# A change to a kernel

A Trainium2 kernel in Tile for eight cores. Each change is traced through the code before it is run; then its result is given, and at the end why.

## The inputs

From the reference program:

~~~python
kernel_name = 'mk_seq_preln_d1_jaxref_r8_c1e600'
_drawn_inputs = setup_float32
def setup_float32(seed: int=0):
    np.random.seed(seed)
    _w = jnp.asarray
    def _L0_attn_setup():
        import jax, jax.numpy as jnp
        import numpy as np
        import math
        N_HEADS = 16
        def _rope_tables(seq_len, head_dim):
            pos = jnp.arange(seq_len, dtype=jnp.float32)
            freqs = jnp.exp(jnp.arange(0, head_dim, 2, dtype=jnp.float32) * (-math.log(10000.0) / head_dim))
            angles = pos[:, None] * freqs[None, :]
            cos_emb = jnp.zeros((seq_len, head_dim), jnp.float32).at[:, 0::2].set(jnp.cos(angles))
            sin_emb = jnp.zeros((seq_len, head_dim), jnp.float32).at[:, 1::2].set(jnp.sin(angles))
            return (cos_emb, sin_emb)
        key = jax.random.key(0)
        ks = jax.random.split(key, 5)
        B, S, D = (2, 256, 128)
        scale = 1.0 / math.sqrt(D)
        return {'x': jax.random.normal(ks[0], (B, S, D), jnp.float32), 'Wq': jax.random.normal(ks[1], (D, D), jnp.float32) * scale, 'Wk': jax.random.normal(ks[2], (D, D), jnp.float32) * scale, 'Wv': jax.random.normal(ks[3], (D, D), jnp.float32) * scale, 'Wo': jax.random.normal(ks[4], (D, D), jnp.float32) * scale}
    _L0_attn_in = _L0_attn_setup()
    def _L0_ffn_setup():
        import jax, jax.numpy as jnp
        import numpy as np
        B, S, H, F, E = (4, 256, 128, 512, 8)
        key = jax.random.key(0)
        ks = jax.random.split(key, 8)
        s = 1.0 / np.sqrt(H)
        sf = 1.0 / np.sqrt(F)
        return {'x': jax.random.normal(ks[0], (B, S, H), jnp.float32), 'wr': jax.random.uniform(ks[1], (H, E), jnp.float32, -s, s), 'br': jax.random.uniform(ks[2], (E,), jnp.float32, -s, s), 'w1': jax.random.uniform(ks[3], (E, H, F), jnp.float32, -s, s), 'b1': jax.random.uniform(ks[4], (E, F), jnp.float32, -s, s), 'w2': jax.random.uniform(ks[5], (E, F, H), jnp.float32, -sf, sf), 'b2': jax.random.uniform(ks[6], (E, H), jnp.float32, -sf, sf)}
    _L0_ffn_in = _L0_ffn_setup()
    _d = {'L0_attn_x': _L0_attn_in['x'], 'L0_attn_Wq': _L0_attn_in['Wq'], 'L0_attn_Wk': _L0_attn_in['Wk'], 'L0_attn_Wv': _L0_attn_in['Wv'], 'L0_attn_Wo': _L0_attn_in['Wo'], 'L0_ffn_wr': _L0_ffn_in['wr'], 'L0_ffn_br': _L0_ffn_in['br'], 'L0_ffn_w1': _L0_ffn_in['w1'], 'L0_ffn_b1': _L0_ffn_in['b1'], 'L0_ffn_w2': _L0_ffn_in['w2'], 'L0_ffn_b2': _L0_ffn_in['b2']}
    _x0 = _d['L0_attn_x']
    _d['L0_attn_x'] = jax.random.normal(jax.random.fold_in(jax.random.key(0), 1), (4, 1024, 128), dtype=_x0.dtype)
    del _x0
    return _d
def setup_float32(seed=0):
    import zlib
    import numpy as np
    out = dict(_drawn_inputs(seed))
    spreads = {}
    factors = {'L0_ffn_b1': 3.119}
    for name, (base, spread) in spreads.items():
        noise = np.random.default_rng([zlib.crc32(name.encode()), seed]).standard_normal(out[name].shape)
        drawn = base * np.exp(spread * noise) if base else spread * noise
        out[name] = jnp.asarray(drawn.astype(out[name].dtype))
    for name, factor in factors.items():
        out[name] = (out[name] * factor).astype(out[name].dtype)
    return out
def setup_inputs():
    return {k: jnp.asarray(v).astype(jnp.bfloat16) for k, v in setup_float32(0).items()}
~~~

## The kernel

This version passes the check below. Lines that stand in the diff are not repeated here, as marked.

~~~python
import math
import ml_dtypes
import numpy as np
import concourse.bass as bass
from concourse import mybir
DT = mybir.dt
# ... lines 7 to 17 stand in the diff
    return {P + "x": (("core_a", "core_b"), None, None)}
def _tables():
    pos = np.arange(S, dtype=np.float64)
    fr = np.exp(np.arange(0, HD, 2, dtype=np.float64) * (-math.log(10000.0) / HD))
    ang = pos[:, None] * fr[None, :]
    t = np.zeros((2, 128, 512), np.float64)
    for half in range(2):
        for q in range(NT):
            tok = half * 512 + np.arange(128) * NT + q
            cols = q * 128 + np.arange(128)
            for j in range(4):
                for i in range(4):
                    t[half, 32 * j + 2 * i, cols] = np.cos(ang[tok, i])
                    t[half, 32 * j + 2 * i + 1, cols] = -np.sin(ang[tok, i])
                t[half, 32 * j + 8, cols] = 1.0
    sel = np.zeros((128, 512), np.float32)
    for h in range(H):
        g, j = divmod(h, 4)
        for r in range(8):
            sel[h * 8 + 2 * (r // 2), g * 128 + 32 * j + r] = 1.0
    ident = np.eye(128, dtype=np.float32)
    cb = np.concatenate([sel, ident], 1).astype(ml_dtypes.bfloat16)
    bcol = np.zeros((128, 1), np.float32)
    for j in range(4):
        bcol[32 * j + 8] = 1.0
    iota = np.tile(np.arange(8, dtype=np.float32)[None], (128, 1))
    cf = np.concatenate([bcol, iota, ident], 1).astype(np.float32)
    return t.astype(np.float16), cb, cf
def kernel(tc, ins, outs):
    nc = tc.nc
    tab_np, cb_np, cf_np = _tables()
    tab_d = nc.inline_tensor(tab_np, name="rope_tab")
    cb_d = nc.inline_tensor(cb_np, name="const_bf")
# ... lines 51 to 64 stand in the diff
        cb = kp.tile([128, 640], BF, name="cb")
# ... lines 66 to 194 stand in the diff
                n = len(grp)
# ... lines 196 to 364 stand in the diff
~~~

## The check

Each version is built for the chip and then run in the instruction-level simulator with its race detector on. The run must end, and the outputs must be finite and agree with the reference within bounds. A version can fail by a data race, a semaphore race, a deadlock, NaN or inf, wrong values, a read of memory that it has not written, or a refusal by the build. The simulator fills memory that was never written with NaN and refuses most reads of bytes that still belong to an earlier tile. Tile gives a tile its slot at its first write; tiles of one tag take their slots in the order in which the code first writes them, while other ready work may be reordered; a deadlock over slots is found when the kernel is built.

## Change 1, to the kernel above

~~~diff
--- before.py
+++ after.py
@@ -7,11 +7,11 @@
 A = mybir.AluOpType
 AF = mybir.ActivationFunctionType
 AX = mybir.AxisListType.X
+ENG = mybir.EngineType
 BF, F32, F16 = DT.bfloat16, DT.float32, DT.float16
 S, D, H, HD, E, F = 1024, 128, 16, 8, 8, 512
 EPS = 1e-5
 NT = 4
-QB = 256
 P = "L0_attn_"
 G = "L0_ffn_"
 def input_shard_spec():
@@ -51,14 +51,27 @@
     cf_d = nc.inline_tensor(cf_np, name="const_f32")
     x_d = ins[P + "x"]
     out = outs[0]
+    V = nc.vector
     with (
         tc.sbuf_pool(name="keep", bufs=1) as kp,
         tc.sbuf_pool(name="work", bufs=2) as wp,
-        tc.sbuf_pool(name="pexp", bufs=6) as ep,
+        tc.sbuf_pool(name="pexp", bufs=4) as ep,
         tc.psum_pool(name="psc", bufs=2) as psc,
         tc.psum_pool(name="ppv", bufs=1) as ppv,
         tc.psum_pool(name="pms", bufs=1) as pms,
     ):
+        msb = pms.tile([128, 2, 256], F32, name="msb")
+        turn = [0]
+        def ms(shape, dt):
+            turn[0] ^= 1
+            ap = msb[: shape[0], turn[0], :]
+            if dt == BF:
+                ap = ap.bitcast(BF)
+            n = int(np.prod(shape[1:]))
+            ap = ap[:, :n]
+            if len(shape) == 3:
+                ap = ap.rearrange("p (a b) -> p a b", b=shape[2])
+            return ap
         half = nc.sync.partition_id() % 2
         xo = kp.tile([128, 8, 128], BF, name="xo")
         tab = kp.tile([128, 2, 512], F16, name="tab")
@@ -66,129 +79,177 @@
         cf = kp.tile([128, 137], F32, name="cf")
         wqk = kp.tile([128, 2, 128], BF, name="wqk")
         wvo = kp.tile([128, 2, 128], BF, name="wvo")
-        xr = x_d[0].rearrange("(h p q) d -> h p q d", h=2, q=NT)
-        hs = [half, 1 - half]
-        for s in range(2):
-            nc.sync.dma_start(out=xo[:, 4 * s : 4 * s + 4, :], in_=xr[bass.ds(hs[s], 1)].squeeze(0))
-        nc.scalar.dma_start(out=cb[:], in_=cb_d[:, :])
-        nc.scalar.dma_start(out=wqk[:, 0, :], in_=ins[P + "Wq"][:, :])
-        nc.scalar.dma_start(out=wqk[:, 1, :], in_=ins[P + "Wk"][:, :])
-        for s in range(2):
-            nc.sync.dma_start(out=tab[:, s, :], in_=tab_d[bass.ds(hs[s], 1)].squeeze(0))
-        nc.scalar.dma_start(out=wvo[:, 0, :], in_=ins[P + "Wv"][:, :])
-        nc.scalar.dma_start(out=wvo[:, 1, :], in_=ins[P + "Wo"][:, :])
-        nc.scalar.dma_start(out=cf[:], in_=cf_d[:, :])
-        sel, ident = cb[:, 0:512], cb[:, 512:640]
-        bcol, iota8, identf = cf[:, 0:1], cf[:, 1:9], cf[:, 9:137]
         w1 = kp.tile([128, E, F], BF, name="w1")
         w2 = kp.tile([128, 4, E, 128], BF, name="w2")
         wr = kp.tile([128, E], BF, name="wr")
         br = kp.tile([1, E], BF, name="br")
         b1 = kp.tile([E, F], BF, name="b1")
-        b2 = kp.tile([1, E * 128], BF, name="b2")
-        nc.sync.dma_start(out=wr[:], in_=ins[G + "wr"][:, :])
-        nc.sync.dma_start(out=br[:], in_=ins[G + "br"][:].unsqueeze(0))
-        nc.sync.dma_start(out=b1[:], in_=ins[G + "b1"][:, :])
-        nc.sync.dma_start(out=b2[:], in_=ins[G + "b2"][:, :].flatten().unsqueeze(0))
-        nc.sync.dma_start(out=w1[:], in_=ins[G + "w1"][:, :, :].rearrange("e h f -> h e f"))
-        w2r = ins[G + "w2"][:, :, :].rearrange("e (c f) h -> c f e h", c=4)
-        for c in range(4):
-            nc.sync.dma_start(out=w2[:, c], in_=w2r[c])
-        vsp = kp.tile([128, 8, H, 32], BF, name="vsp")
-        nc.gpsimd.memset(vsp[:], 0.0)
-        nc.gpsimd.memset(vsp[:, :, :, 8:9], 1.0)
+        b2 = kp.tile([E, 128], BF, name="b2")
+        xr = x_d[0].rearrange("(h p q) d -> h p q d", h=2, q=NT)
+        hs = [half, 1 - half]
+        sel, ident = cb[:, 0:512], cb[:, 512:640]
+        bcol, iota8, identf = cf[:, 0:1], cf[:, 1:9], cf[:, 9:137]
+        with tc.manual_schedule(engines={ENG.SP}):
+            for s in range(2):
+                nc.sync.dma_start(out=xo[:, 4 * s : 4 * s + 4, :], in_=xr[bass.ds(hs[s], 1)].squeeze(0))
+            for s in range(2):
+                nc.sync.dma_start(out=tab[:, s, :], in_=tab_d[bass.ds(hs[s], 1)].squeeze(0))
+            nc.sync.dma_start(out=cf[:], in_=cf_d[:, :])
+            nc.sync.dma_start(out=wvo[:, 1, :], in_=ins[P + "Wo"][:, :])
+            nc.sync.dma_start(out=wr[:], in_=ins[G + "wr"][:, :])
+            nc.sync.dma_start(out=br[:], in_=ins[G + "br"][:].unsqueeze(0))
+            nc.sync.dma_start(out=b1[:], in_=ins[G + "b1"][:, :])
+            nc.sync.dma_start(out=b2[:], in_=ins[G + "b2"][:, :])
+            nc.sync.dma_start(out=w1[:], in_=ins[G + "w1"][:, :, :].rearrange("e h f -> h e f"))
+            w2r = ins[G + "w2"][:, :, :].rearrange("e (c f) h -> c f e h", c=4)
+            for c in range(4):
+                nc.sync.dma_start(out=w2[:, c], in_=w2r[c])
         epsc = kp.tile([128, 1], F32, name="epsc")
         nc.gpsimd.memset(epsc[:], EPS)
-        mhalf = kp.tile([128, 2], F32, name="mhalf")
+        scr = kp.tile([128, 1], F32, name="scr")
+        vsp = kp.tile([128, 8, H, 9], BF, name="vsp")
+        nc.gpsimd.memset(vsp[:], 1.0)
+        mhalf = kp.tile([128, 4], F32, name="mhalf")
         nc.gpsimd.memset(mhalf[:], -0.5)
         ones_f = kp.tile([1, 128], F32, name="ones_f")
         nc.gpsimd.memset(ones_f[:], 1.0)
-        ones_b = kp.tile([1, 128], BF, name="ones_b")
-        nc.gpsimd.memset(ones_b[:], 1.0)
-        wts = kp.tile([128, 2, 512], BF, name="wts")
-        for m in range(2):
-            pw = psc.tile([128, 3, 512], F32, name="sc")
-            nc.tensor.matmul(pw[:, 0, :], lhsT=wqk[:, m, :], rhs=sel, start=True, stop=True)
-            nc.scalar.activation(wts[:, m, :], pw[:, 0, :], AF.Copy)
-        wvoT = kp.tile([128, 2, 128], BF, name="wvoT")
-        pw = ppv.tile([128, 2, 128], F32, name="pv")
-        for m in range(2):
-            nc.tensor.matmul(pw[:, m, :], lhsT=wvo[:, m, :], rhs=ident, start=True, stop=True)
-        nc.scalar.activation(wvoT[:], pw[:], AF.Copy)
-        wrf = kp.tile([128, E], F32, name="wrf")
-        nc.gpsimd.tensor_copy(wrf[:], wr[:])
-        brf = kp.tile([1, E], F32, name="brf")
-        nc.gpsimd.tensor_copy(brf[:], br[:])
         xnT = kp.tile([128, 8, 128], BF, name="xnT")
-        for s in range(2):
-            st = wp.tile([128, 4, 6], F32, name="st")
-            for q in range(4):
-                nc.vector.bn_stats(st[:, q, :], xo[:, 4 * s + q, :])
-            m2 = wp.tile([128, 4], F32, name="m2")
-            d2 = wp.tile([128, 4], F32, name="d2")
-            v2 = wp.tile([128, 4], F32, name="v2")
-            nc.vector.tensor_tensor(d2[:], st[:, :, 1], st[:, :, 4], A.subtract)
-            nc.vector.tensor_tensor(v2[:], st[:, :, 2], st[:, :, 5], A.add)
-            nc.vector.tensor_tensor(d2[:], d2[:], d2[:], A.mult)
-            nc.vector.scalar_tensor_tensor(v2[:], d2[:], 32.0, v2[:], A.mult, A.add)
-            sd = wp.tile([128, 4], F32, name="sd")
-            nc.scalar.activation(sd[:], v2[:], AF.Sqrt, scale=1.0 / 128, bias=epsc[:])
-            nc.vector.tensor_tensor(m2[:], st[:, :, 1], st[:, :, 4], A.add)
-            nc.vector.tensor_scalar(m2[:], m2[:], 0.5, None, A.mult)
-            rs = wp.tile([128, 4], F32, name="rs")
-            nc.vector.reciprocal(rs[:], sd[:])
-            xn = wp.tile([128, 4, 128], BF, name="xn")
-            for q in range(4):
-                nc.vector.tensor_scalar(
-                    xn[:, q, :], xo[:, 4 * s + q, :], m2[:, q : q + 1], rs[:, q : q + 1], A.subtract, A.mult
-                )
-            pt = psc.tile([128, 4, 128], BF, name="sc")
-            for q in range(4):
-                nc.tensor.transpose(pt[:, q, :], xn[:, q, :], ident)
-            nc.scalar.activation(xnT[:, 4 * s : 4 * s + 4, :], pt[:], AF.Copy)
+        xnTf = xnT[:].rearrange("p q t -> p (q t)")
         ksp = kp.tile([128, 4, 1024], BF, name="ksp")
         qsp = kp.tile([128, 4, 512], BF, name="qsp")
-        def proj_qk(g):
-            for m, s in ((0, 0), (1, 0), (1, 1)):
-                pp = pms.tile([128, 512], F32, name="ms")
-                nc.tensor.matmul(
-                    pp[:],
-                    lhsT=wts[:, m, g * 128 : g * 128 + 128],
-                    rhs=xnT[:, 4 * s : 4 * s + 4, :].rearrange("p q t -> p (q t)"),
-                    start=True,
-                    stop=True,
+        wts = kp.tile([128, 2, 512], BF, name="wts")
+        wvoT = kp.tile([128, 2, 128], BF, name="wvoT")
+        wrf = kp.tile([128, E], F32, name="wrf")
+        brf = kp.tile([1, E], F32, name="brf")
+        def rope(m, g, src, s, c0, n):
+            if m == 0:
+                V.tensor_tensor(qsp[:, g, c0 : c0 + n], src, tab[:, 0, c0 : c0 + n], A.mult)
+            else:
+                V.scalar_tensor_tensor(
+                    ksp[:, g, s * 512 + c0 : s * 512 + c0 + n], src, bcol, tab[:, s, c0 : c0 + n], A.add, A.mult
                 )
-                if m == 0:
-                    nc.vector.tensor_tensor(qsp[:, g, :], pp[:], tab[:, 0, :], A.mult)
-                else:
-                    nc.vector.scalar_tensor_tensor(
-                        ksp[:, g, s * 512 : s * 512 + 512], pp[:], bcol, tab[:, s, :], A.add, A.mult
-                    )
-        def proj_v():
-            for s in range(2):
-                pp = pms.tile([128, 4, 128], F32, name="ms")
+        def proj(m, g, dst, s, c0, n):
+            nc.tensor.matmul(
+                dst,
+                lhsT=wts[:, m, g * 128 : g * 128 + 128],
+                rhs=xnTf[:, s * 512 + c0 : s * 512 + c0 + n],
+                start=True,
+                stop=True,
+            )
+        with tc.manual_schedule(engines={ENG.PE, ENG.Activation}):
+            nc.scalar.dma_start(out=wqk[:, 0, :], in_=ins[P + "Wq"][:, :])
+            nc.scalar.dma_start(out=cb[:], in_=cb_d[:, :])
+            nc.scalar.dma_start(out=wqk[:, 1, :], in_=ins[P + "Wk"][:, :])
+            nc.scalar.dma_start(out=wvo[:, 0, :], in_=ins[P + "Wv"][:, :])
+            nc.scalar.activation(scr[:], epsc[:], AF.Sqrt)
+            pw = psc.tile([128, 3, 512], F32, name="sc")
+            for m in range(2):
+                nc.tensor.matmul(pw[:, m, :], lhsT=wqk[:, m, :], rhs=sel, start=True, stop=True)
+                nc.scalar.activation(wts[:, m, :], pw[:, m, :], AF.Copy)
+            nc.tensor.matmul(pw[:, 2, 0:128], lhsT=wvo[:, 0, :], rhs=ident, start=True, stop=True)
+            st = kp.tile([128, 8, 6], F32, name="st")
+            m2 = kp.tile([128, 8], F32, name="m2")
+            d2 = kp.tile([128, 8], F32, name="d2")
+            v2 = kp.tile([128, 8], F32, name="v2")
+            rs = kp.tile([128, 8], F32, name="rs")
+            nb = kp.tile([128, 4], F32, name="nb")
+            xn = kp.tile([128, 8, 128], BF, name="xn")
+            def stats(s):
+                r = slice(4 * s, 4 * s + 4)
                 for q in range(4):
-                    nc.tensor.matmul(pp[:, q, :], lhsT=xnT[:, 4 * s + q, :], rhs=wvoT[:, 0, :], start=True, stop=True)
-                nc.vector.tensor_copy(
-                    vsp[:, 4 * s : 4 * s + 4, :, 0:8], pp[:].rearrange("p q (h r) -> p q h r", r=8)
-                )
-        proj_qk(0)
-        proj_v()
-        ctxq = {}
-        def attention(b):
-            ctxq[b] = wp.tile([128, 2, 128], BF, name="ctxq")
-            units = [(g, m, j) for g in range(4) for m in range(4) for j in range(4)]
-            groups = [units[i : i + 3] for i in range(0, len(units), 3)]
-            state = {}
+                    V.bn_stats(st[:, 4 * s + q, :], xo[:, 4 * s + q, :])
+                V.tensor_tensor(d2[:, r], st[:, r, 1], st[:, r, 4], A.subtract)
+                V.tensor_tensor(v2[:, r], st[:, r, 2], st[:, r, 5], A.add)
+                V.tensor_tensor(d2[:, r], d2[:, r], d2[:, r], A.mult)
+                V.scalar_tensor_tensor(v2[:, r], d2[:, r], 32.0, v2[:, r], A.mult, A.add)
+                V.tensor_tensor(m2[:, r], st[:, r, 1], st[:, r, 4], A.add)
+                V.tensor_scalar(m2[:, r], m2[:, r], 0.5, None, A.mult)
+            def norm(q, eng):
+                eng.tensor_scalar(xn[:, q, :], xo[:, q, :], m2[:, q : q + 1], rs[:, q : q + 1], A.subtract, A.mult)
+            stats(0)
+            sd = kp.tile([128, 4], F32, name="sd")
+            nc.scalar.activation(sd[:], v2[:, 0:4], AF.Sqrt, scale=1.0 / 128, bias=epsc[:])
+            nc.scalar.activation(scr[:], epsc[:], AF.Exp)
+            V.reciprocal(rs[:, 0:4], sd[:])
+            pt = ms([128, 4, 128], BF)
+            for q in range(4):
+                norm(q, V)
+                nc.tensor.transpose(pt[:, q, :], xn[:, q, :], ident)
+            V.tensor_copy(xnT[:, 0:2, :], pt[:, 0:2, :])
+            nc.scalar.activation(xnT[:, 2:4, :], pt[:, 2:4, :], AF.Copy)
+            pj = psc.tile([128, 3, 512], F32, name="sc")
+            proj(0, 0, pj[:, 1, 0:128], 0, 0, 128)
+            proj(1, 0, pj[:, 0, :], 0, 0, 512)
+            proj(0, 1, pj[:, 1, 128:256], 0, 0, 128)
+            proj(1, 1, pj[:, 2, :], 0, 0, 512)
+            rope(0, 0, pj[:, 1, 0:128], 0, 0, 128)
+            rope(1, 0, pj[:, 0, :], 0, 0, 512)
+            rope(0, 1, pj[:, 1, 128:256], 0, 0, 128)
+            rope(1, 1, pj[:, 2, :], 0, 0, 512)
+            nc.scalar.activation(wvoT[:, 0, :], pw[:, 2, 0:128], AF.Copy)
+            def pre_steps():
+                stats(1)
+                ve = wp.tile([128, 4], F32, name="ve4")
+                V.tensor_scalar(ve[:], v2[:, 4:8], 1.0 / 128, EPS, A.mult, A.add)
+                nc.gpsimd.tensor_tensor(rs[:, 4:8], ve[:], mhalf[:], A.pow)
+                def vproj(s):
+                    for hh in range(2):
+                        pp = ms([128, 2, 128], F32)
+                        for q in range(2):
+                            k = 4 * s + 2 * hh + q
+                            nc.tensor.matmul(pp[:, q, :], lhsT=xnT[:, k, :], rhs=wvoT[:, 0, :], start=True, stop=True)
+                        V.tensor_copy(
+                            vsp[:, 4 * s + 2 * hh : 4 * s + 2 * hh + 2, :, 0:8],
+                            pp.rearrange("p q (h r) -> p q h r", r=8),
+                        )
+                vproj(0)
+                for q in range(4, 8):
+                    norm(q, V)
+                yield
+                pt = ms([128, 4, 128], BF)
+                for q in range(4):
+                    nc.tensor.transpose(pt[:, q, :], xn[:, 4 + q, :], ident)
+                V.tensor_copy(xnT[:, 4:8, :], pt)
+                for g in range(2):
+                    for c in range(2):
+                        pp = ms([128, 256], F32)
+                        proj(1, g, pp, 1, c * 256, 256)
+                        rope(1, g, pp, 1, c * 256, 256)
+                yield
+                vproj(1)
+                yield
+                for g in (2, 3):
+                    pp = ms([128, 128], F32)
+                    proj(0, g, pp, 0, 0, 128)
+                    rope(0, g, pp, 0, 0, 128)
+                    for s in range(2):
+                        for c in range(2):
+                            pp = ms([128, 256], F32)
+                            proj(1, g, pp, s, c * 256, 256)
+                            rope(1, g, pp, s, c * 256, 256)
+                        yield
+                pp = ms([128, 128], F32)
+                nc.tensor.matmul(pp, lhsT=wvo[:, 1, :], rhs=ident, start=True, stop=True)
+                V.tensor_copy(wvoT[:, 1, :], pp)
+                nc.gpsimd.tensor_copy(wrf[:], wr[:])
+                nc.gpsimd.tensor_copy(brf[:], br[:])
+                for g in range(4):
+                    for c0, n in ((128, 128), (256, 256)):
+                        pp = ms([128, n], F32)
+                        proj(0, g, pp, 0, c0, n)
+                        rope(0, g, pp, 0, c0, n)
+                    yield
+            pvt = {}
+            ctxq = [kp.tile([128, 128], BF, name=f"ctxq{b}") for b in range(4)]
             def qk(grp):
                 sc = psc.tile([128, 3, 512], F32, name="sc")
-                for a in range(2):
-                    for u, (g, m, j) in enumerate(grp):
-                        kt = 2 * m + a
+                for a in range(4):
+                    for u, (b, g, m, j) in enumerate(grp):
+                        kt = 4 * m + a
                         nc.tensor.matmul(
-                            sc[:, u, a * 256 : a * 256 + 256],
+                            sc[:, u, a * 128 : a * 128 + 128],
                             lhsT=ksp[32 * j : 32 * j + 9, g, kt * 128 : kt * 128 + 128],
-                            rhs=qsp[32 * j : 32 * j + 9, g, b * 256 : b * 256 + 256],
+                            rhs=qsp[32 * j : 32 * j + 9, g, b * 128 : b * 128 + 128],
                             start=True,
                             stop=True,
                         )
@@ -196,169 +257,194 @@
                 pe = ep.tile([128, 3, 512], BF, name="pe")
                 nc.scalar.activation(pe[:, :n, :], sc[:, :n, :], AF.Exp, scale=1.0 / math.sqrt(HD))
                 return pe
-            def pv(grp, pe):
-                for gg in sorted({g for g, _, _ in grp}):
-                    for a in range(2):
-                        for u, (g, m, j) in enumerate(grp):
-                            if g != gg:
-                                continue
-                            kt = 2 * m + a
-                            if kt == 0 and j == 0:
-                                state["pv"] = ppv.tile([128, 256], F32, name="pv")
-                            nc.tensor.matmul(
-                                state["pv"][32 * j : 32 * j + 32, :],
-                                lhsT=vsp[:, kt, 4 * g + j, :],
-                                rhs=pe[:, u, a * 256 : a * 256 + 256],
-                                start=kt == 0,
-                                stop=kt == 7,
-                                skip_group_check=True,
-                            )
-                    if (gg, 3, 3) in grp:
-                        finish(gg)
-            def finish(g):
-                cu = wp.tile([128, 256], BF, name="cu")
-                nc.vector.tensor_copy(cu[:], state["pv"][:])
-                pt = pms.tile([128, 2, 4, 32], BF, name="ms")
-                for t in range(2):
-                    nc.tensor.transpose(
-                        pt[:, t].rearrange("p j r -> p (j r)"), cu[:, t * 128 : t * 128 + 128], ident
-                    )
-                rc = wp.tile([128, 2, 4, 1], F32, name="rc")
-                nc.vector.reciprocal(rc[:], pt[:, :, :, 8:9])
-                nc.vector.tensor_tensor(
-                    ctxq[b][:, :, g * 32 : g * 32 + 32].rearrange("p t (j r) -> p t j r", r=8),
-                    pt[:, :, :, 0:8],
-                    rc[:].to_broadcast([128, 2, 4, 8]),
+            def normctx(b, h0, h1):
+                n = h1 - h0
+                rc = wp.tile([128, n, 1], F32, name="rc")
+                V.reciprocal(rc[:], pvt[b][:, h0:h1, 8:9])
+                V.tensor_tensor(
+                    ctxq[b][:, h0 * 8 : h1 * 8].rearrange("p (j r) -> p j r", r=8),
+                    pvt[b][:, h0:h1, 0:8],
+                    rc[:].to_broadcast([128, n, 8]),
                     A.mult,
                 )
-            prev = None
-            for i, grp in enumerate(groups):
-                pe = qk(grp)
-                if b == 0 and i in (1, 4, 7):
-                    proj_qk({1: 1, 4: 2, 7: 3}[i])
-                if prev is not None:
-                    pv(*prev)
-                prev = (grp, pe)
-            pv(*prev)
-        every = [kp.tile([128, 8, 256], BF, name=f"every{b}") for b in range(2)]
-        def ffn(b):
-            pt = pms.tile([128, 2, 128], BF, name="ms")
-            for t in range(2):
-                nc.tensor.transpose(pt[:, t, :], ctxq[b][:, t, :], ident)
-            cT = wp.tile([128, 2, 128], BF, name="cT")
-            nc.vector.tensor_copy(cT[:], pt[:])
-            py = pms.tile([128, 2, 128], F32, name="ms")
-            for t in range(2):
-                nc.tensor.matmul(py[:, t, :], lhsT=cT[:, t, :], rhs=wvoT[:, 1, :], start=True, stop=True)
-            x1 = wp.tile([128, 2, 128], F32, name="x1")
-            nc.vector.tensor_tensor(x1[:], py[:], xo[:, 2 * b : 2 * b + 2, :], A.add)
-            st = wp.tile([128, 2, 6], F32, name="st2")
-            mv = wp.tile([128, 2, 2], F32, name="mv")
-            for t in range(2):
-                nc.vector.bn_stats(st[:, t, :], x1[:, t, :])
-                nc.vector.bn_aggr(mv[:, t, :], st[:, t, :])
-            ve = wp.tile([128, 2], F32, name="ve")
-            nc.vector.tensor_scalar(ve[:], mv[:, :, 1], EPS, None, A.add)
-            rs = wp.tile([128, 2], F32, name="rs2")
-            nc.gpsimd.tensor_tensor(rs[:], ve[:], mhalf[:], A.pow)
-            xn = wp.tile([128, 2, 128], F32, name="xn2")
-            for t in range(2):
-                nc.vector.tensor_scalar(
-                    xn[:, t, :], x1[:, t, :], mv[:, t, 0:1], rs[:, t : t + 1], A.subtract, A.mult
-                )
-            px = pms.tile([128, 2, 128], F32, name="ms")
-            for t in range(2):
-                nc.tensor.transpose(px[:, t, :], xn[:, t, :], identf)
-            xTf = wp.tile([128, 2, 128], F32, name="xTf")
-            nc.vector.tensor_copy(xTf[:], px[:])
-            xTb = wp.tile([128, 2, 128], BF, name="xTb")
-            nc.gpsimd.tensor_copy(xTb[:], xTf[:])
-            pr = pms.tile([128, 2, E], F32, name="ms")
-            for t in range(2):
-                nc.tensor.matmul(pr[:, t, :], lhsT=xTf[:, t, :], rhs=wrf[:], start=True, stop=False)
-                nc.tensor.matmul(pr[:, t, :], lhsT=ones_f[:], rhs=brf[:], start=False, stop=True)
-            oh = wp.tile([128, 2, E], BF, name="oh")
-            ohf = wp.tile([128, 2, E], F32, name="ohf")
-            for t in range(2):
+            def pv(grp, pe):
+                for u, (b, g, m, j) in enumerate(grp):
+                    h = 4 * g + j
+                    first = b not in pvt
+                    if first:
+                        pvt[b] = ppv.tile([128, H, 9], F32, name="pv")
+                    for a in range(4):
+                        nc.tensor.matmul(
+                            pvt[b][:, h, :],
+                            lhsT=pe[:, u, a * 128 : a * 128 + 128],
+                            rhs=vsp[:, 4 * m + a, h, :],
+                            start=first and a == 0,
+                            stop=m == 1 and a == 3,
+                            skip_group_check=True,
+                        )
+                    if (g, m, j) == (3, 1, 3):
+                        normctx(b, 0 if b < 3 else 12, 16)
+                    if b == 3 and (g, m, j) == (2, 1, 3):
+                        normctx(b, 0, 12)
+            x1s = [kp.tile([128, 128], F32, name=f"x1_{b}") for b in range(4)]
+            ohs = [kp.tile([128, E], F32, name=f"oh_{b}") for b in range(4)]
+            hst = [kp.tile([128, 4, 128], F32, name=f"hst_{b}") for b in range(3)]
+            hT = [kp.tile([128, 4, 128], BF, name=f"hT_{b}") for b in range(4)]
+            ob = kp.tile([128, 4, 128], BF, name="ob")
+            def ffn1(b):
+                last = b == 3
+                pt = ms([128, 128], BF)
+                nc.tensor.transpose(pt, ctxq[b][:], ident)
+                cT = wp.tile([128, 128], BF, name="cT")
+                V.tensor_copy(cT[:], pt)
+                yield 1
+                py = ms([128, 128], F32)
+                nc.tensor.matmul(py, lhsT=cT[:], rhs=wvoT[:, 1, :], start=True, stop=True)
+                x1 = x1s[b]
+                V.tensor_tensor(x1[:], py, xo[:, b, :], A.add)
+                st2 = wp.tile([128, 6], F32, name="st2")
+                mv = wp.tile([128, 2], F32, name="mv")
+                V.bn_stats(st2[:], x1[:])
+                V.bn_aggr(mv[:], st2[:])
+                ve = wp.tile([128, 1], F32, name="ve")
+                V.tensor_scalar(ve[:], mv[:, 1:2], EPS, None, A.add)
+                r2 = wp.tile([128, 1], F32, name="r2")
+                nc.gpsimd.tensor_tensor(r2[:], ve[:], mhalf[:, 0:1], A.pow)
+                xn2 = wp.tile([128, 128], F32, name="xn2")
+                V.tensor_scalar(xn2[:], x1[:], mv[:, 0:1], r2[:], A.subtract, A.mult)
+                yield 2
+                yield 2
+                px = ms([128, 128], F32)
+                nc.tensor.transpose(px, xn2[:], identf)
+                xTf = wp.tile([128, 128], F32, name="xTf")
+                V.tensor_copy(xTf[:], px)
+                xTb = wp.tile([128, 128], BF, name="xTb")
+                nc.gpsimd.tensor_copy(xTb[:], xTf[:])
+                yield 1
+                pr = ms([128, E], F32)
+                nc.tensor.matmul(pr, lhsT=xTf[:], rhs=wrf[:], start=True, stop=False)
+                nc.tensor.matmul(pr, lhsT=ones_f[:], rhs=brf[:], start=False, stop=True)
                 m8 = wp.tile([128, 8], F32, name="m8")
                 i8 = wp.tile([128, 8], DT.uint32, name="i8")
-                nc.vector.max(m8[:], pr[:, t, :])
-                nc.vector.max_index(i8[:], m8[:], pr[:, t, :])
-                nc.vector.tensor_scalar(oh[:, t, :], iota8, i8[:, 0:1], None, A.is_equal)
-            nc.vector.tensor_copy(ohf[:], oh[:])
-            po = pms.tile([E, 2, 128], F32, name="ms")
-            for t in range(2):
-                nc.tensor.matmul(po[:, t, :], lhsT=oh[:, t, :], rhs=ident, start=True, stop=True)
-            ohT = wp.tile([E, 256], BF, name="ohT")
-            nc.vector.tensor_copy(ohT[:], po[:].rearrange("p t q -> p (t q)"))
-            xm = wp.tile([128, E, 2, 128], BF, name="xm")
-            for c in range(4):
-                pm = pms.tile([128, 2, 2, 128], F32, name="ms")
-                for e2 in range(2):
-                    for t in range(2):
-                        e = 2 * c + e2
+                V.max(m8[:], pr)
+                V.max_index(i8[:], m8[:], pr)
+                oh = wp.tile([128, E], BF, name="oh")
+                V.tensor_scalar(oh[:], iota8, i8[:, 0:1], None, A.is_equal)
+                nc.gpsimd.tensor_copy(ohs[b][:], oh[:])
+                yield 1
+                xm = wp.tile([128, E, 128], BF, name="xm")
+                for c in range(2):
+                    pm = ms([128, 4, 128], BF)
+                    for e in range(4):
+                        nc.tensor.transpose(
+                            pm[:, e, :], oh[:, 4 * c + e : 4 * c + e + 1].to_broadcast([128, 128]), ident
+                        )
+                    V.tensor_tensor(
+                        xm[:, 4 * c : 4 * c + 4, :], pm, xTb[:].unsqueeze(1).to_broadcast([128, 4, 128]), A.mult
+                    )
+                    yield 1
+                po = ms([E, 128], BF)
+                nc.tensor.transpose(po, oh[:], ident)
+                ohT = wp.tile([E, 128], BF, name="ohT")
+                V.tensor_copy(ohT[:], po)
+                yield 1
+                pb = ms([128, 128], F32)
+                nc.tensor.matmul(pb, lhsT=ohT[:], rhs=b2[:], start=True, stop=True)
+                V.tensor_tensor(x1[:], pb, x1[:], A.add)
+                for c2 in range(2):
+                    ph = ms([128, 2, 128], F32)
+                    for c in range(2):
+                        fc = 2 * c2 + c
+                        for e in range(E):
+                            nc.tensor.matmul(
+                                ph[:, c, :],
+                                lhsT=w1[:, e, fc * 128 : fc * 128 + 128],
+                                rhs=xm[:, e, :],
+                                start=e == 0,
+                                stop=False,
+                            )
+                            if e in (2, 5):
+                                yield 0
                         nc.tensor.matmul(
-                            pm[:, e2, t, :],
-                            lhsT=oh[:, t, e : e + 1].to_broadcast([128, 128]),
-                            rhs=ident,
-                            start=True,
-                            stop=True,
-                        )
-                nc.vector.tensor_tensor(
-                    xm[:, 2 * c : 2 * c + 2].rearrange("p e t q -> p e (t q)"),
-                    pm[:].rearrange("p e t q -> p e (t q)"),
-                    xTb[:].rearrange("p t q -> p (t q)").unsqueeze(1).to_broadcast([128, 2, 256]),
-                    A.mult,
-                )
-            hT = wp.tile([128, 4, 256], BF, name="hT")
-            for c2 in range(2):
-                ph = pms.tile([128, 2, 256], F32, name="ms")
-                for c in range(2):
-                    fc = 2 * c2 + c
-                    for e in range(E):
-                        nc.tensor.matmul(
-                            ph[:, c, :],
-                            lhsT=w1[:, e, fc * 128 : fc * 128 + 128],
-                            rhs=xm[:, e].rearrange("p t q -> p (t q)"),
-                            start=e == 0,
-                            stop=False,
-                        )
-                    nc.tensor.matmul(
-                        ph[:, c, :], lhsT=b1[:, fc * 128 : fc * 128 + 128], rhs=ohT[:], start=False, stop=True
-                    )
-                nc.scalar.activation(hT[:, 2 * c2 : 2 * c2 + 2, :], ph[:], AF.Gelu)
-            ob = wp.tile([128, 2, 128], BF, name="ob")
-            for t in range(2):
-                acc = x1[:, t, :]
+                            ph[:, c, :], lhsT=b1[:, fc * 128 : fc * 128 + 128], rhs=ohT[:], start=False, stop=True
+                        )
+                        yield 0
+                    if last:
+                        nc.scalar.activation(hT[b][:, 2 * c2 : 2 * c2 + 2, :], ph, AF.Gelu)
+                    else:
+                        V.tensor_copy(hst[b][:, 2 * c2 : 2 * c2 + 2, :], ph)
+            def ffn2(b):
+                pf = psc.tile([128, 3, 512], F32, name="sc")
+                acc = x1s[b][:]
                 for eh in range(2):
-                    pf = pms.tile([128, 4, 128], F32, name="ms")
-                    pff = pf[:].rearrange("p e h -> p (e h)")
                     for c in range(4):
                         nc.tensor.matmul(
-                            pff,
-                            lhsT=hT[:, c, t * 128 : t * 128 + 128],
+                            pf[:, eh, :],
+                            lhsT=hT[b][:, c, :],
                             rhs=w2[:, c, 4 * eh : 4 * eh + 4, :].rearrange("p e h -> p (e h)"),
                             start=c == 0,
-                            stop=False,
-                        )
-                    nc.tensor.matmul(pff, lhsT=ones_b[:], rhs=b2[:, eh * 512 : eh * 512 + 512], start=False, stop=True)
+                            stop=c == 3,
+                        )
+                        yield
                     for e4 in range(4):
                         e = 4 * eh + e4
-                        last = e == E - 1
-                        nxt = ob[:, t, :] if last else wp.tile([128, 128], F32, name="acc")[:]
-                        nc.vector.scalar_tensor_tensor(
-                            nxt, pf[:, e4, :], ohf[:, t, e : e + 1], acc, A.mult, A.add
+                        nxt = ob[:, b, :] if e == E - 1 else wp.tile([128, 128], F32, name="acc")[:]
+                        V.scalar_tensor_tensor(
+                            nxt, pf[:, eh, e4 * 128 : e4 * 128 + 128], ohs[b][:, e : e + 1], acc, A.mult, A.add
                         )
                         acc = nxt
-            with tc.collective(replica_groups=[list(range(8))], shared_outs=[every[b][:]], sems=1) as cc:
-                (recv,) = cc.sems
-                inc = cc.remote_dma_broadcast_einops(
-                    every[b][:], ob[:].rearrange("p t d -> p (t d)"), remote_sem=recv, repeat="R p f -> S p R f"
-                )
-                cc.wait_inc(recv, inc if isinstance(inc, int) else 16, acquire=[every[b][:]])
+            units = []
+            for b in range(4):
+                order = [(0, 0), (1, 0), (0, 1), (1, 1), (2, 0), (2, 1), (3, 0), (3, 1)] if b == 0 else [
+                    (g, m) for g in range(4) for m in range(2)
+                ]
+                units += [(b, g, m, j) for g, m in order for j in range(4)]
+            groups = [units[i : i + 3] for i in range(0, len(units), 3)]
+            pend = [pre_steps()]
+            def fill():
+                while pend:
+                    try:
+                        next(pend[0])
+                        return
+                    except StopIteration:
+                        pend.pop(0)
+            started = set()
+            pes = [qk(groups[0])]
+            fill()
+            pes.append(qk(groups[1]))
+            fill()
+            for i, grp in enumerate(groups):
+                if i >= 1 and i + 1 < len(groups):
+                    pes.append(qk(groups[i + 1]))
+                pv(grp, pes[i])
+                for b in range(3):
+                    if b in pvt and b not in started and (b, 3, 1, 3) in grp:
+                        started.add(b)
+                        pend.append(ffn1(b))
+                fill()
+            while pend:
+                fill()
+            for b in range(3):
+                nc.scalar.activation(hT[b][:], hst[b][:], AF.Gelu)
+            def f2all():
+                for b in range(3):
+                    yield from ffn2(b)
+            f2 = f2all()
+            for k in ffn1(3):
+                for _ in range(2 * k):
+                    next(f2, None)
+            for _ in f2:
+                pass
+            evA = kp.tile([128, 8, 384], BF, name="evA")
+            evB = kp.tile([128, 8, 128], BF, name="evB")
             dst = out[:, :, :].flatten().rearrange("(r p q) -> p r q", r=8, p=128)
-            nc.sync.dma_start(out=dst[:, :, b * 256 : b * 256 + 256], in_=every[b][:])
-        attention(0)
-        ffn(0)
-        attention(1)
-        ffn(1)
+            def exchange(ev, src, c0, n):
+                with tc.collective(replica_groups=[list(range(8))], shared_outs=[ev[:]], sems=1) as cc:
+                    (recv,) = cc.sems
+                    inc = cc.remote_dma_broadcast_einops(ev[:], src, remote_sem=recv, repeat="R p f -> S p R f")
+                    cc.wait_inc(recv, inc if isinstance(inc, int) else 16, acquire=[ev[:]])
+                nc.sync.dma_start(out=dst[:, :, c0 : c0 + n], in_=ev[:])
+            exchange(evA, ob[:, 0:3, :].rearrange("p t d -> p (t d)"), 0, 384)
+            for _ in ffn2(3):
+                pass
+            exchange(evB, ob[:, 3, :], 384, 128)
~~~

### Trace

**Step 1. The hunks in order.**
- Constants: `ENG` is added and `QB` removed.
- Pools: `pexp` goes 6 to 4. `pms` now holds one tile `msb` [128,2,256] F32, and `ms()` hands out alternate halves.
- Loads: SP DMAs go into a `manual_schedule` block, the others stay on ACT. `b2` becomes [E,128].
- `vsp` becomes 9 wide and filled with 1.0; `mhalf` becomes 4 wide; `ones_b` is gone.
- Prologue: PE and ACT are in code order. `pw` and `pj` use tag `sc`, and ropes read `pj`.
- `pre_steps` is a generator that produces the remaining projections.
- Attention uses four 128-query blocks. PV has the probabilities stationary and `pvt[b]` [128,16,9] as output.
- `ffn1` is a generator over `msb`; `ffn2` uses tag `sc`.
- The driver interleaves these; two exchanges follow, 384 and 128 columns.

**Step 2. PSUM space and half size.** `sc` is 3×2048 B with two slots, so 6 banks. `pvt` is 16×9×4 = 576 B, padded to one bank. `msb` is 2×256×4 = 2048 B, one bank. The total is 8 of 8. A half is 1024 B: 256 F32 or, after the bitcast, 512 bf16. `ms([128,4,128], BF)` needs 512 and `ms([128,2,128], F32)` needs 256, so every request fits.

**Step 3. Do two accumulation groups share the `msb` bank?** The Trainium skill's PSUM page states that a matmul with first_mm clears the written bits of the whole 2 KiB bank on the quadrants it writes, and keeps the data. Damage therefore needs an open group, with another start in the bank before its last matmul. `pr` has two adjacent matmuls. `ph` opens at `start=e == 0` and yields at e = 2 and 5. During those yields `fill()` advances only `pend[0]`, so the driver emits just `qk` (tag `sc`) and `pv` (`ppv`). For block 3 the yields are 0, so `range(2*k)` is empty. The next `c` starts only after the `b1` matmul with `stop=True`. PE is in code order, so none intervenes. A finished half awaiting its VectorE read loses only bits.

**Step 4. `pvt` accumulation.** `start=first and a == 0` is true only for the first matmul of a block: head 0, key tile 0, M = 128, so all four quadrants. That clears the bank. Head 0 at a = 1 to 3 adds. Head 1 at a = 0 finds clear bits in its nine columns and overwrites, then adds; its m = 1 unit adds four more. This is the sanctioned idiom, with disjoint columns. In group 10 the units are (0,3,1,2), (0,3,1,3), (1,0,0,0): `normctx(0,0,16)` is emitted after the second, before `pvt[1]` is first written. With one slot, the new tile waits for that reader. Block 3 reads heads 0 to 11 while heads 12 to 15 remain; Tile orders two engines on one bank of a tensor, and the bits survive a read.

**Step 5. Is each projection written before its `qk` or `pv`?** Block 0's groups are: 0 = g0m0 j0-2; 1 = g0m0 j3, g1m0 j0-1; 2 = g1m0 j2-3, g0m1 j0; 5 = g1m1 j3, g2m0 j0-1; 8 = g3m0 j0-2.
- `qk(groups[0])` and `[1]` use first-half keys of g 0 and 1, from `pj`.
- The first `fill` emits `vproj(0)`, and the second emits `ksp` second halves for g 0 and 1.
- At i = 0, `pv(0)` reads `vsp` tiles 0 to 3, and the fill after it emits `vproj(1)`.
- At i = 1, `qk(2)` reads g0m1, ready. Its `pv` is at i = 2, after `vproj(1)`.
- g2 is filled at i = 1 and first read by `qk(5)` at i = 4; g3 at i = 2, read by `qk(8)` at i = 7.
- Query columns 128 to 511 of g0 come at i = 3; `qk(10)` at i = 9 reads them. g3 comes at i = 6.
- `ffn1(0)` joins at i = 10, after `pre_steps` has ended at i = 7, so `wvoT[:,1]`, `wrf` and `brf` exist.
No read precedes its writer.

**Step 6. Slots of `sc` and `pe`.** `pw` and `pj` hold the two `sc` slots. The last read of `pw` is the `wvoT[:, 0, :]` copy, emitted before `qk(groups[0])`; the last of `pj` is `rope(1, 1, ...)`, also before. At i = 1, `qk(2)` needs group 0's slot, whose exp is already emitted. At most two or three `pe` tiles live at once, out of 4. In the tail, each `pf` is consumed by its own add chain. `acc` has two slots, and each link between the first and the last reads one and writes the other. In code order every slot frees before its next first write, so fixed PE and ACT order forms no cycle.

**Step 7. Row tiles in one bank.** `qk` has K = 9 at partitions 32j. Different units go to different banks `sc[:, u]`, and all four `a` in one bank use one j, so no two row tiles meet there. The exp read separates reuse of a slot.

**Step 8. Values.** `sc` is keys × queries, 128 columns per key tile, so `lhsT=pe[...]` with `vsp` gives queries × 9, column 8 being the sum of exponentials. The memset 1.0 leaves that column intact since `vproj` writes 0:8. `normctx` places head h at h*8, matching `(h r)`. The second-half variance is v2/128 + EPS to −0.5, the same quantity as sqrt plus reciprocal. The b2 term moves to `ohT.T @ b2`, added into `x1` before the chain, and b1 still goes through `ohT`. Transposing `oh[:, e]` broadcast gives the mask on every partition, as `pm` needs.

**Step 9. Operand legality.** Does a transpose write the bf16 halves safely? Its outputs are unit step, 128 long, at 4-byte boundaries, as the PSUM page asks of paired 2-byte writes. GpSimd touches only SBUF, among it `wr`, `br`, `xTf`, `oh`, `ve`. VectorE ops take one PSUM tensor each, and write only SBUF. `ap.bitcast(BF)` and `manual_schedule` are builder interfaces whose definitions are not printed.

**Step 10. Gelu and exchange.** `hst` for blocks 0 to 2 is filled before the drain ends, then Gelu writes `hT`, then `ffn2` reads. `hT[3]` is complete when `ffn1(3)` is exhausted. `evA` takes columns 0 to 383 and `evB` 384 to 511; 8×128×512 equals 4×1024×128. Separate tiles and a `wait_inc` with acquire precede each output DMA.

**Step 11. Weighing.** No fault was reached. The riskiest access is the `ph` accumulation held open across yields in the shared `msb` bank. `next(pend[0])` closes it: one generator runs at a time, and the code between yields leaves that bank alone. What remains is unseen builder behaviour around the bitcast view and the manual order. The forecast is a pass.

Verdict before the run: it passes the check (chance of passing: 77 in 100).

### Result

The version passed the check.

## Why change 1 passed

A near version read memory that it had not written, or went out of bounds:

~~~text
concourse.bass_interp.WorkerFailure: Worker process crashed during simulation: 1 (exit code 1), 2 (exit code 1), 3 (exit code 1), 4 (exit code 1), 5 (exit code 1), 6 (exit code 1), 7 (exit code 1), 8 (exit code 1)
Worker 1 raised RuntimeError: Attempt to read data for sbuf tensor ksp_155 (id: 24) accessed memory that's uninitialized
(The other workers' errors are in this exception's `raised`, and on stderr.)
~~~

From that version to this one:

~~~diff
--- before.py
+++ after.py
@@ -228,5 +228,5 @@
                             proj(1, g, pp, s, c * 256, 256)
                             rope(1, g, pp, s, c * 256, 256)
-                            yield
+                        yield
                 pp = ms([128, 128], F32)
                 nc.tensor.matmul(pp, lhsT=wvo[:, 1, :], rhs=ident, start=True, stop=True)
~~~

The narrowest place is the hand-set order in `pre_steps`: a projection must be emitted before the `qk` that reads it, since a writer emitted later cannot supply an earlier read. This follows from the code.

In the passing version `yield` stands in the `for s` body, so g 2 and 3 take four segments. The fills at i = 1 to 4 emit g2 s0, g2 s1, g3 s0 and g3 s1. The call `pes.append(qk(groups[i + 1]))` reads g2 m0 at i = 4 and g2 m1 at i = 5, then g3 m0 at i = 7 and g3 m1 at i = 8. Each half is three or four trips early. Query columns 128 and up of g0 come at i = 5 and are read by `qk(groups[10])` at i = 9.

In the near version `yield` stood in the `for c` body: eight segments, at i = 1 to 8. The last, g3's final 256 keys, came in the fill at i = 8, after that trip's `qk(groups[9])`, whose units (0, 3, 1, 0) and (0, 3, 1, 1) read key tiles 4 to 7. The message names `ksp` as uninitialized, which matches; it names no instruction, but by this count `qk(groups[9])` is the only reader of `ksp` emitted before its writer. The g0 query columns would also have come late, at i = 9 (not run).

On a chip. No chip run of this version is shown, and a pass in the simulator leaves that open.

The trace in hindsight. The forecast was right. Step 5 looked at the deciding place, but ran the generator as if it yielded once per g. False there: "g2 is filled at i = 1" (its second-half keys come at i = 2); "g3 at i = 2" (i = 3 and 4); "g0 come at i = 3" (i = 5); "g3 comes at i = 6" (i = 8); "ended at i = 7" (last segment i = 8, exhausted at i = 9). Its conclusion survives the recount. Step 11 named the `ph` group as riskiest, although the near version broke in `ksp`. Step 9 left the `bitcast` view and `manual_schedule` unprinted; the pass settles that the build takes them.

To carry over. When a generator feeds projections into a hand-ordered loop, count its yields at their exact indentation and compare, trip by trip, the fill that writes each slice with the `qk` that first reads it, including which comes first within a trip.
